# A change to a kernel

A Trainium2 kernel in raw Bass for eight cores. Each change is traced through the code before it is run; then its result is given, and at the end why.

## The inputs

The reference program's inputs, by name, type and shape, before any split over the cores:

~~~text
L0_attn_h_t: float32 [4, 1024, 128]
L0_attn_W_DQ: float32 [128, 32]
L0_attn_b_DQ: float32 [32]
L0_attn_W_UQ: float32 [32, 1024]
L0_attn_b_UQ: float32 [1024]
L0_attn_W_DKV: float32 [128, 32]
L0_attn_b_DKV: float32 [32]
L0_attn_W_UK: float32 [32, 1024]
L0_attn_b_UK: float32 [1024]
L0_attn_W_UV: float32 [32, 1024]
L0_attn_b_UV: float32 [1024]
L0_attn_W_QR: float32 [32, 256]
L0_attn_b_QR: float32 [256]
L0_attn_W_KR: float32 [128, 32]
L0_attn_b_KR: float32 [32]
L0_attn_W_O: float32 [1024, 128]
L0_attn_b_O: float32 [128]
L0_ffn_wqkv: float32 [2, 128, 1536]
L0_ffn_q_scale: float32 [2, 64]
L0_ffn_k_scale: float32 [2, 64]
L0_ffn_wo: float32 [2, 512, 128]
L0_ffn_ln_g: float32 [2, 128]
L0_ffn_ln_b: float32 [2, 128]
L0_ffn_w1: float32 [2, 128, 682]
L0_ffn_b1: float32 [2, 682]
L0_ffn_w2: float32 [2, 341, 128]
L0_ffn_b2: float32 [2, 128]
L0_c: float32 [4, 128]
L0_wmod: float32 [128, 768]
~~~

## The kernel

This version passes the check below. Parts that the changes do not touch are left out, as marked.

~~~python
from contextlib import ExitStack
import numpy as np
import concourse.bass as bass
from concourse import mybir
ALU = mybir.AluOpType
ACT = mybir.ActivationFunctionType
AX = mybir.AxisListType
F32 = mybir.dt.float32
F16 = mybir.dt.float16
BF16 = mybir.dt.bfloat16
P = 128
B, S, D = 4, 1024, 128
NCORES = 8
T, NT = 116, 5
NQ = T * NT
LT, OWN, LEAD = 5, 576, 4
TR, NR = 112, 4
NX = LT + NR
# ... lines 19 to 21 left out
H, DK, DC, DR = 8, 128, 32, 32
# ... lines 23 to 26 left out
QSPLIT = (slice(0, 4 * T), slice(4 * T, NQ))
# ... lines 28 to 32 left out
NQB = 3
SPLIT = 3 * DC
DEPTH, LH, LD, WIN = 2, 8, 64, 64
HALO = DEPTH * (WIN + 2)
assert OWN + TR * NR == S and NQ == OWN + LEAD and 2 * OWN + LEAD >= S + HALO and TOKENS == OWN + WIN
INNER = LH * LD
PAIRS = LH // 2
LOC_SCALE = 8.0
HID = D * 4 * 2 // 3
FC = 3
FCW = [P, P, HID - 2 * P]
FPAD = FC * P
NORM_FLOOR2 = 1e-24
# ... lines 46 to 64 left out
        self.data = ctx.enter_context(nc.psum_tensor(name, [P, width], F32))
# ... lines 66 to 79 left out
def latent_keys(nc, g):
    with ExitStack() as ctx:
        sb, sem = g.sba, g.sem
# ... lines 83 to 95 left out
        lnv, newton, rstd = sb("lnv", [P, NX]), sb("newton1", [P, 4, NX]), sb("rstd", [P, NX])
# ... lines 97 to 100 left out
        rows = lambda i: slice(0, P if i < LT else TR)
# ... lines 102 to 122 left out
            sp.dma_start(g.brow[:, :], g.d["brow"][0].partition_broadcast(P)).then_inc(g.mla_in, 16)
            for l in range(DEPTH):
                sp.dma_start(g.ffn[:, l], g.d["ffn"][l]).then_inc(g.ffn_in, 16)
            sp.dma_start(g.rope[:, :, :, :], g.d["rope"]).then_inc(g.ffn_in, 16)
            sp.dma_start(g.mask[:, :, :], g.d["mask"]).then_inc(g.ffn_in, 16)
            sp.dma_start(g.ident_bf[:, :], g.d["ident_bf"]).then_inc(g.ffn_in, 16)
        @block.gpsimd
        def _(pool):
            fills = [(g.k2[LAT:P, :], 0.0), (g.k2[LAT:LAT + 1, :], 1.0), (g.q2[LAT:P, :, :], 0.0)]
            fills += [(part, 0.0) for part in (g.hT[LD:P, :, 0:1], g.gT[LD:P, :, 0:1], g.kT[:, :, :, 0:WIN], g.v_mix[0:WIN, 0, :])]
            fills += [(g.hid[FCW[2] // 32 * 32:P, 2, :], 1.0), (g.mean_w[:, :], 1.0 / D)]
            g.fills = len(fills) + 1
            for n, (part, value) in enumerate(fills):
                pool.memset(part, value).then_inc(g.filled, 1)
                pool.wait_ge(g.filled, n + 1)
            pool.wait_ge(early_in, 16)
            pool.tensor_scalar(g.edge[:, :], ident, ec("flag")[:, 0:1], None, ALU.mult).then_inc(g.filled, 1)
        @block.vector
        def _(dve):
            dve.memset(g.eps[:, :], EPS).then_inc(eps_set, 1)
            dve.memset(g.ln_shift[:, :], 0.5 * LN_SHIFT * float(np.log(2)))
# ... lines 144 to 146 left out
            def statistics(k):
                dve.wait_ge(x_in[k], 16)
                for i in GROUPS[k]:
                    dve.bn_stats(stats[rows(i), i, :], x(i)).then_inc(stat_done, 1)
                for n, i in enumerate(GROUPS[k]):
                    dve.wait_ge(stat_done, 2 * GROUPS[k].start + n + 1)
                    dve.bn_aggr(mv[rows(i), i, :], stats[rows(i), i, :]).then_inc(stat_done, 1)
            def deviations(k):
                cols = slice(GROUPS[k].start, GROUPS[k].stop)
                var, raw, half, prod = (newton[:, i, cols] for i in range(4))
                dve.wait_ge(stat_done, 2 * GROUPS[k].stop)
                dve.tensor_scalar(var, mv[:, cols, 1], EPS, None, ALU.add)
                dve.wait_ge(rstd_raw, k + 1)
                dve.scalar_tensor_tensor(out=half, in0=raw, scalar=-0.5, in1=raw, op0=ALU.mult, op1=ALU.mult).then_inc(rstd_step, 1)
                dve.wait_ge(rstd_step, 3 * k + 1)
                dve.tensor_tensor(prod, half, var, ALU.mult).then_inc(rstd_step, 1)
                dve.wait_ge(rstd_step, 3 * k + 2)
                dve.scalar_tensor_tensor(out=rstd[:, cols], in0=prod, scalar=1.5, in1=raw, op0=ALU.add, op1=ALU.mult).then_inc(rstd_step, 1)
# ... lines 165 to 171 left out
            def normalise(k):
                dve.wait_ge(rstd_step, 3 * k + 3)
                for i in GROUPS[k]:
                    dve.tensor_scalar(xn[rows(i), i, :], x(i), mv[rows(i), i, 0:1], rstd[rows(i), i:i + 1],
# ... lines 176 to 202 left out
        def _(act):
# ... lines 204 to 207 left out
            def deviations(k):
# ... lines 209 to 213 left out
                act.activation(newton[:, 1, cols], lnv[:, cols], ACT.Exp, scale=-0.5).then_inc(rstd_raw, 1)
# ... lines 215 to 252 left out
        def _(pe):
# ... lines 254 to 259 left out
            def turn(k):
# ... lines 261 to 295 left out
HEAD_AT = dict(
# ... lines 297 to 301 left out
    rows=((7.31,), (14.10,), (24.00,), (34.11,), (44.94,), (53.02,), (62.98,), (72.30,)),
    place=((7.22,), (20.96,), (27.85,), (39.90,), (48.79,), (59.78,), (68.81,), (74.09,)),
    score=((8.45, 8.75, 10.40, 10.70, 11.14, 11.44, 12.59, 12.89, 13.01, 13.61), (18.33, 18.34, 18.65, 18.66, 19.50, 21.39, 21.40, 22.60, 22.61, 25.61), (26.18, 26.19, 28.50, 28.80, 29.10, 30.97, 32.90, 33.20, 35.30, 35.59), (35.89, 36.06, 36.69, 37.85, 39.43, 40.44, 40.45, 42.75, 43.07, 43.65), (46.69, 47.29, 47.59, 47.60, 48.55, 48.86, 50.76, 52.26, 53.00, 53.01), (56.49, 57.36, 57.37, 58.10, 58.71, 58.86, 58.99, 60.14, 62.44, 65.48), (65.98, 67.88, 68.41, 69.34, 69.35, 71.26, 71.56, 71.96, 72.06, 72.37), (76.05, 76.06, 77.24, 77.83, 77.93, 77.94, 79.93, 79.94, 79.96, 79.97)),
    exp=((9.55, 9.68, 9.98, 9.99, 11.78, 13.28, 14.18, 15.68, 19.17, 21.35), (21.36, 21.37, 21.38, 24.35, 27.35, 27.36, 27.37, 27.51, 27.82, 28.15), (30.14, 30.15, 30.16, 30.17, 30.18, 30.19, 33.02, 33.03, 40.80, 42.20), (42.21, 42.22, 42.23, 42.68, 42.69, 42.98, 43.38, 45.48, 47.09, 48.59), (48.84, 48.85, 51.84, 53.34, 53.35, 53.36, 54.44, 54.45, 54.48, 60.38), (61.18, 61.19, 61.20, 61.21, 63.47, 63.48, 63.49, 63.50, 67.51, 68.82), (68.83, 68.84, 68.85, 69.12, 69.13, 69.14, 69.15, 69.16, 70.62, 75.55), (75.56, 77.45, 78.95, 78.96, 78.97, 78.98, 84.65, 84.66, 86.05, 93.25)),
    weigh=((10.71, 10.72, 13.80, 13.81, 14.40, 15.00, 15.01, 19.15), (19.16, 20.30, 20.31, 21.06, 24.01, 24.02, 25.31, 27.52), (30.67, 33.22, 34.10, 34.90, 35.29, 35.86, 36.83, 36.84), (37.13, 37.14, 42.73, 43.64, 43.74, 45.74, 45.75, 45.84), (47.80, 47.81, 52.49, 54.70, 54.71, 55.29, 55.30, 58.37), (58.70, 63.68, 63.69, 63.70, 63.71, 64.28, 64.29, 68.54), (68.76, 71.66, 72.26, 72.27, 72.28, 72.29, 72.67, 76.45), (77.92, 78.72, 78.94, 79.95, 80.14, 80.15, 80.16, 80.44)),
    sum=((19.25, 23.85), (28.47, 29.27, 29.28), (37.55, 37.56, 37.57), (46.34, 47.56, 47.79), (58.47, 62.74), (68.75, 72.68), (77.23, 78.93), (81.95, 81.96, 81.97, 81.98, 86.25, 86.26)),
    invert=((24.77,), (32.50,), (37.29,), (50.24,), (68.55,), (79.82,), (89.46,), (103.68,)),
    divide=((30.53,), (33.92,), (45.11,), (52.53,), (69.64,), (83.77,), (100.97,), (108.09,)))
# ... lines 310 to 331 left out
NSB, NOB = 2, 2
# ... lines 333 to 350 left out
def latent_heads(nc, g):
    with ExitStack() as ctx:
        sb, sem = g.sba, g.sem
# ... lines 354 to 376 left out
        lnv, raw, var, half, prod = (sb(n, [P, LT]) for n in ("lnv2", "raw2", "var2", "half2", "prod2"))
# ... lines 378 to 411 left out
        def _(pe):
# ... lines 413 to 419 left out
            def max_scores(u, t):
# ... lines 421 to 427 left out
                of = q1[:, u % NQB, t * T:(t + 1) * T]
# ... lines 429 to 474 left out
            def sum_weights(u, n):
# ... lines 476 to 480 left out
                of = sums[:, u % 2, n, :] if len(part) > 1 else probs[:, part[0], :]
# ... lines 482 to 532 left out
        def _(act):
# ... lines 534 to 548 left out
            def exps(u, c):
# ... lines 550 to 559 left out
                if tile is None:
                    out, of = probs[:, tiles[0]:tiles[-1] + 1, QSPLIT[1]], bank_s[n % NSB][:, 0:4 * T].rearrange("p (t n) -> p t n", n=T)
                else:
                    out, of = probs[:, tile, QSPLIT[0]], bank_s[n % NSB][:, 0:4 * T]
                act.activation(out, of, ACT.Exp).then_inc(exp_done, 1)
            def place_maxima(u):
                pair = pair_of["rows", u]
                pair.wait_full(act, ("rows", u))
                if u == 0:
                    act.wait_ge(g.filled, g.fills)
# ... lines 570 to 580 left out
            def deviations(i):
# ... lines 582 to 585 left out
                act.activation(raw[:, tiles], lnv[:, tiles], ACT.Exp, scale=-0.5).then_inc(rstd_raw, 1)
# ... lines 587 to 589 left out
        def _(dve):
# ... lines 591 to 604 left out
            def maximum(u, t):
# ... lines 606 to 612 left out
            def divide(u):
                dve.wait_ge(inverted, u + 1)
                head = slice(u % STACK * DC, (u % STACK + 1) * DC)
                for j in range(4):
                    rows = slice(DC * j, DC * (j + 1))
# ... lines 618 to 632 left out
            def rows_of(i):
# ... lines 634 to 646 left out
                dve.tensor_scalar(var[:, tiles], g.mv2[:, tiles, 1], EPS, None, ALU.add)
# ... lines 648 to 651 left out
                dve.scalar_tensor_tensor(out=half[:, tiles], in0=raw[:, tiles], scalar=-0.5, in1=raw[:, tiles], op0=ALU.mult, op1=ALU.mult).then_inc(rstd_step, 1)
                dve.wait_ge(rstd_step, 3 * i + 1)
                dve.tensor_tensor(prod[:, tiles], half[:, tiles], var[:, tiles], ALU.mult).then_inc(rstd_step, 1)
                dve.wait_ge(rstd_step, 3 * i + 2)
                dve.scalar_tensor_tensor(out=g.rstd2[:, tiles], in0=prod[:, tiles], scalar=1.5, in1=raw[:, tiles], op0=ALU.add, op1=ALU.mult).then_inc(rstd_step, 1)
# ... lines 657 to 669 left out
            run(dict(low0=lambda: low_keys(0), low1=lambda: low_keys(1), query_lo=query_lo, reduce=maximum, bias_add=bias, values_out=latent_values,
                     invert=invert, divide=divide, add=lambda stack, i: add_output(stack, i) if stack < LAST else None))
# ... lines 672 to 674 left out
        def _(pool):
# ... lines 676 to 710 left out
            def rotary_sin(l, i):
                half = LD // 2
                for j in range(2):
                    to, of = slice(j * half, (j + 1) * half), slice((1 - j) * half, (2 - j) * half)
                    pool.tensor_tensor(g.rope_l[:, l, :, 2 + i, to], g.rope[:, :, 2 + i, to],
                                       gain[:, l, i:i + 1, of].to_broadcast([P, LT, half]), ALU.mult).then_inc(g.prepared, 1)
# ... lines 717 to 728 left out
            for u in range(H):
                if u >= 2:
                    pool.wait_ge(sum_mm, u - 1)
                for n, part in enumerate(SUMS[u]):
                    for t in part[1:]:
                        pool.wait_ge(exp_done, u * NCH + chunk_of[t] + 1)
                        wait(pool, sum_step, steps)
                        before = probs[:, t - 1, :] if t == part[1] else sums[:, u % 2, n, :]
                        pool.tensor_tensor(sums[:, u % 2, n, :], before, probs[:, t, :], ALU.add).then_inc(sum_step, 1)
                        steps += 1
# ... lines 739 to 804 stand in the diff
        self.n, self.l, self.t, self.two = n, n // LT, n % LT, n % 2
        self.own = slice(self.t * P, (self.t + 1) * P)
        self.keys = [slice(self.t * P + w * WIN, self.t * P + w * WIN + P) for w in range(2)]
class Group:
    def __init__(self, m, l, tiles):
        self.m, self.l, self.tiles = m, l, tiles
# ... lines 811 to 849 left out
def local_layers(nc, g):
    with ExitStack() as ctx:
        sb = lambda n, s, d=F32: ctx.enter_context(nc.sbuf_tensor(f"local_{n}", s, d))
        sem = lambda n: g.sem(f"local_{n}")
        ident = g.early[:, 0:P]
        sc1, a0, bank_f, sc0, bank_t, bank_p, a1, bank_o = (Bank(ctx, nc, g, f"bank_{n}") for n in ("sc1", "a0", "f", "sc0", "t", "p", "a1", "ol"))
# ... lines 856 to 862 stand in the diff
        neg_max, sums, rsum = (sb(n, [P, 2, 2, PAIRS]) for n in ("neg_max", "sums", "rsum"))
        probs, pT = sb("probs", [P, 2, 2, PAIRS, P]), sb("pT", [P, 2, 2, PAIRS, P])
        oT = sb("oT", [P, 2, PAIRS, P])
        W = GROUP_W
        cen, cen2, lnv, rstd, hn = (sb(n, [P, W]) for n in ("cen", "cen2", "lnv", "rstd", "hn"))
        gated = sb("gated", [P, D])
# ... lines 869 to 872 left out
        ssq_done, ln_done, rinv_raw_done, newton_step = (sem(n) for n in ("ssq_done", "ln_done", "rinv_raw_done", "newton_step"))
# ... lines 874 to 887 left out
        for grp in GROUPS:
            last = grp is GROUPS[-1]
            for name in ("turn_x", "mean", "var"):
                f_of[name, grp.m] = bank_t if last else bank_f
            for n in range(len(grp.shares)):
                f_of["up", grp.m, n] = (bank_t, bank_s[0])[n % 2] if last else bank_f
            f_of["down", grp.m] = bank_s[1] if last else bank_f
        for name, which in stages_in_order:
            if name in ("q", "k", "v", "proj"):
# ... lines 897 to 899 left out
            elif name in ("qT", "kT"):
                bank_t.use((name, which[0].n), 1)
            elif name == "score":
                for h in range(2):
                    bank_s[h].use(which[0].n, 1)
            elif name == "turn":
                bank_p.use((which[0].n, which[1]), 1)
            elif name == "weigh":
                bank_o.use(which[0].n, 1)
            elif name == "load":
                bank_f.use(("load", which[0]), 2)
            elif name == "shift":
                bank_f.use(("shift", which[0]), 1)
            elif name == "turn_x":
                f_of[name, which[0].m].use((name, which[0].m), 2)
            elif name in ("mean", "var", "down"):
                f_of[name, which[0].m].use((name, which[0].m), 1)
            elif name == "up":
                f_of[name, which[0].m, which[1]].use(("up", which[0].m, which[1]), len(which[0].shares[which[1]]))
# ... lines 919 to 927 left out
        def _(pe):
# ... lines 929 to 936 left out
            def load(i):
# ... lines 938 to 940 left out
                else:
                    f_of["down", LOAD_AFTER[i]].wait_read(pe, ("down", LOAD_AFTER[i]))
                bank_f.wait_free(pe, ("load", i))
                turn_rows(bank_f, tiles)
            def project(t, name, columns):
                bank = a_of[name, t.n]
                bank_f.wait_read(pe, ("load", LOAD_OF[t.n]))
# ... lines 948 to 950 left out
            def shift(l):
                pe.wait_ge(g.ffn_in, 16 * (DEPTH + 3))
                bank_f.wait_free(pe, ("shift", l))
# ... lines 954 to 956 left out
            def turn_heads(t, name, i):
                pe.wait_ge(unit_done[i], t.n + 1)
                bank_t.wait_free(pe, (name, t.n))
                for c in range(PAIRS):
                    mm = pe.transpose(bank_t.data[:, c * P:(c + 1) * P], flat(rot[:, t.two, i])[:, c * P:(c + 1) * P], ident)
                mm.then_inc(bank_t.full, 1)
            def score(t):
                bank_t.wait_read(pe, ("qT", t.n))
                bank_t.wait_read(pe, ("kT", t.n))
# ... lines 966 to 969 left out
                for p in range(PAIRS):
                    for w in range(2):
                        for h in range(2):
                            dims = slice(h * LD, (h + 1) * LD)
                            mm = pe.matmul(bank_s[h].data[w * WIN:(w + 1) * WIN, p * P:(p + 1) * P], qT[dims, t.two, p, w * WIN:(w + 1) * WIN],
                                           kT[dims, t.l, p, t.keys[w]], start=False, stop=(p == PAIRS - 1))
                            if p == PAIRS - 1 and w == 1:
                                mm.then_inc(bank_s[h].full, 1)
            def turn(t, h):
# ... lines 979 to 983 left out
            def weigh(t):
# ... lines 985 to 987 left out
                pe.wait_ge(v_shift[t.two], 32 * (t.n // 2 + 1))
# ... lines 989 to 996 left out
            def proj(t):
                bank = a_of["proj", t.n]
                bank_o.wait_read(pe, t.n)
                bank.wait_free(pe, ("proj", t.n))
# ... lines 1001 to 1003 left out
            def turn_x(grp):
                bank = f_of["turn_x", grp.m]
                a_of["proj", grp.last].wait_read(pe, ("proj", grp.last))
                bank.wait_free(pe, ("turn_x", grp.m))
                turn_rows(bank, grp.tiles)
            def mean(grp):
                bank = f_of["mean", grp.m]
                f_of["turn_x", grp.m].wait_read(pe, ("turn_x", grp.m))
                bank.wait_free(pe, ("mean", grp.m))
                pe.matmul(bank.data[:, 0:grp.w], mean_w[:, :], gT[:, grp.l, grp.own], start=True, stop=True).then_inc(bank.full, 1)
            def var(grp):
                bank = f_of["var", grp.m]
                pe.wait_ge(sq_done, grp.m + 1)
                bank.wait_free(pe, ("var", grp.m))
                pe.matmul(bank.data[:, 0:grp.w], mean_w[:, :], cen2[:, 0:grp.w], start=True, stop=True).then_inc(bank.full, 1)
            def up(grp, i):
                bank = f_of["up", grp.m, i]
                pe.wait_ge(hn_done, grp.m + 1)
                bank.wait_free(pe, ("up", grp.m, i))
# ... lines 1023 to 1026 left out
            def down(grp):
                bank = f_of["down", grp.m]
                for i in range(len(grp.shares)):
                    f_of["up", grp.m, i].wait_read(pe, ("up", grp.m, i))
                bank.wait_free(pe, ("down", grp.m))
                for n in range(len(grp.tiles)):
                    for c in range(FC):
                        mm = pe.matmul(bank.data[:, n * D:(n + 1) * D], hid[:, c, n * P:(n + 1) * P], w2(grp.l)[:, c, :],
                                       start=(c == 0), stop=(c == FC - 1))
                mm.then_inc(bank.full, 1)
            def warm_after(of, n):
                def stage(*which):
                    of(*which)
# ... lines 1040 to 1042 left out
            def warm_score(t):
                score(t)
                if t.n == 0 or t.n >= 2 * LT - 2:
                    keep_warm(pe, g, bank_p.data, 4)
            def warm_shift(l):
                keep_warm(pe, g, bank_p.data, 2)
                shift(l)
# ... lines 1050 to 1052 left out
            run(dict(load=warm_after(load, 2), q=lambda t: project(t, "q", 0), k=lambda t: project(t, "k", 1), v=warm_after(lambda t: project(t, "v", 2), 2),
                     qT=warm_after(lambda t: turn_heads(t, "qT", 0), 4), kT=warm_after(lambda t: turn_heads(t, "kT", 1), 3), shift=warm_shift, score=warm_score, turn=turn,
                     weigh=weigh, proj=proj, turn_x=warm_after(turn_x, 3), mean=warm_after(mean, 3), var=warm_after(var, 5), up=up, down=down))
        @block.scalar
        def _(act):
            def load_out(i):
                l, tiles = LOADS[i]
                n = len(tiles) * P
                bank_f.wait_full(act, ("load", i))
                act.activation(hT[0:LD, l, tiles[0] * P:tiles[0] * P + n], bank_f.data[0:LD, 0:n], ACT.Identity).then_inc(bank_f.free, 1)
            def copy_out(t, name, i):
# ... lines 1064 to 1067 left out
                act.activation(flat(qk[:, t.two, i]), bank.data[:, :], ACT.Identity).then_inc(copied[i], 1)
                act.activation(flat(sq[:, t.two, i]), bank.data[:, :], ACT.Square).then_inc(bank.free, 1)
            def v_out(t):
# ... lines 1071 to 1074 left out
            def rnorm(t):
                act.wait_ge(ssq_done, t.n + 1)
                wait(act, rinv_raw_done, t.n)
                act.activation(lnq[:, :], ssq[:, t.two].rearrange("p i h -> p (i h)"), ACT.Ln, scale=float(2 ** LN_SHIFT)).then_inc(ln_done, 1)
                act.wait_ge(ln_done, t.n + 1)
                wait(act, newton_step, (t.n - 1) * 3)
                act.activation(rinv_raw[:, t.two].rearrange("p i h -> p (i h)"), lnq[:, :], ACT.Exp, scale=-0.5, bias=g.ln_shift[:, 0:1]).then_inc(rinv_raw_done, 1)
            def qT_out(t):
                bank_t.wait_full(act, ("qT", t.n))
# ... lines 1084 to 1086 left out
                act.activation(qT[:, t.two], grid(bank_t.data[:, :]), ACT.Identity).then_inc(bank_t.free, 1)
            def exp(t, h):
# ... lines 1089 to 1093 left out
                for p in range(PAIRS):
                    ex = act.activation(probs[:, t.two, h, p, :], bank.data[:, p * P:(p + 1) * P], ACT.Exp,
                                        bias=neg_max[:, t.two, h, p:p + 1], accum_out=sums[:, t.two, h, p:p + 1])
                ex.then_inc(bank.free, 1)
            def o_out(t):
                bank_o.wait_full(act, t.n)
                if t.n >= 2:
                    a_of["proj", t.n - 2].wait_full(act, ("proj", t.n - 2))
                act.activation(flat(oT[:, t.two]), bank_o.data[:, :], ACT.Identity).then_inc(bank_o.free, 1)
            def turn_x_out(grp):
                bank = f_of["turn_x", grp.m]
                bank.wait_full(act, ("turn_x", grp.m))
                act.activation(gT[0:LD, grp.l, grp.own], bank.data[0:LD, 0:grp.w], ACT.Identity).then_inc(bank.free, 1)
            def cen2_(grp):
                bank = f_of["mean", grp.m]
                bank.wait_read(act, ("mean", grp.m))
                act.activation(cen2[:, 0:grp.w], cen[:, 0:grp.w], ACT.Square).then_inc(sq_done, 1)
            def rstd_(grp):
                bank = f_of["var", grp.m]
                bank.wait_full(act, ("var", grp.m))
                act.activation(lnv[:, 0:grp.w], bank.data[:, 0:grp.w], ACT.Ln, bias=g.eps[:, 0:1]).then_inc(bank.free, 1)
                bank.wait_read(act, ("var", grp.m))
                act.activation(rstd[:, 0:grp.w], lnv[:, 0:grp.w], ACT.Exp, scale=-0.5).then_inc(rstd_done, 1)
            def gelu(grp, i):
                bank = f_of["up", grp.m, i]
                gates = [(n, c) for n, (side, c) in enumerate(grp.shares[i]) if side]
                if grp.m > 0 and i == 0:
                    last = len(GROUPS[grp.m - 1].shares) - 1
                    f_of["up", grp.m - 1, last].wait_read(act, ("up", grp.m - 1, last))
                for n, c in gates:
                    bank.wait_full(act, ("up", grp.m, i))
# ... lines 1125 to 1128 left out
            run(dict(raw=g.raw_deviations, load_out=load_out, q_out=lambda t: copy_out(t, "q", 0), k_out=lambda t: copy_out(t, "k", 1), v_out=v_out, rnorm=rnorm,
                     qT_out=qT_out, exp=exp, o_out=o_out, turn_x_out=turn_x_out, cen2=cen2_, rstd=rstd_, gelu=gelu))
        @block.vector
        def _(dve):
            def load_shift(i):
                l, tiles = LOADS[i]
                at, n = tiles[0] * P + 1, len(tiles) * P
                bank_f.wait_full(dve, ("load", i))
                dve.tensor_copy(hT[LD:P, l, at:at + n], bank_f.data[LD:P, 0:n]).then_inc(bank_f.free, 1)
            def rotate(t, name, i):
                bank = a_of[name, t.n]
                bank.wait_read(dve, (name, t.n), but=1)
                if t.n >= 2:
                    bank_t.wait_full(dve, (name + "T", t.n - 2))
                dve.tensor_tensor(rot[:, t.two, i], bank.data[:, :].rearrange("p (h d) -> p h d", d=LD),
                                  g.rope_l[:, t.l, t.t:t.t + 1, i, :].to_broadcast([P, LH, LD]), ALU.mult).then_inc(bank.free, 1)
                wait(dve, ln_done, t.n - 1)
                dve.tensor_reduce(ssq[:, t.two, i, :], sq[:, t.two, i], AX.X, ALU.add).then_inc(ssq_raw[i], 1)
# ... lines 1147 to 1153 stand in the diff
                dve.wait_ge(rinv_raw_done, t.n + 1)
                dve.scalar_tensor_tensor(out=half, in0=raw, scalar=-0.5, in1=raw, op0=ALU.mult, op1=ALU.mult).then_inc(newton_step, 1)
                dve.wait_ge(newton_step, t.n * 3 + 1)
                dve.tensor_tensor(prod, half, both(ssq[:, t.two]), ALU.mult).then_inc(newton_step, 1)
                dve.wait_ge(newton_step, t.n * 3 + 2)
                wait(dve, unit_done[0], t.n - 1)
                dve.scalar_tensor_tensor(out=both(rinv[:, t.two]), in0=prod, scalar=1.5, in1=raw, op0=ALU.add, op1=ALU.mult).then_inc(newton_step, 1)
            def norm_k(t):
                dve.wait_ge(newton_step, t.n * 3 + 3)
                dve.wait_ge(added_done[1], t.n + 1)
                dve.tensor_tensor(rot[:, t.two, 1], rot[:, t.two, 1], rinv[:, t.two, 1, :, None].to_broadcast([P, LH, LD]),
                                  ALU.mult).then_inc(unit_done[1], 1)
            def kT_out(t):
                bank_t.wait_full(dve, ("kT", t.n))
                dve.tensor_copy(kT[:, t.l, :, WIN + t.own.start:WIN + t.own.stop], grid(bank_t.data[:, :])).then_inc(bank_t.free, 1)
            def maximum(t, h):
# ... lines 1170 to 1173 left out
                dve.tensor_reduce(neg_max[:, t.two, h, :], grid(bank.data[:, :]), AX.X, ALU.max, negate=True).then_inc(max_done[h], 1)
            def divide(t, h):
                bank_s[h].wait_read(dve, t.n)
                wait(dve, p_norm[h], t.n - 1)
                dve.reciprocal(rsum[:, t.two, h, :], sums[:, t.two, h, :]).then_inc(rsum_done[h], 1)
            def turn_out(t, h):
                bank_p.wait_full(dve, (t.n, h))
                weighed(dve, t.n - 2)
                dve.tensor_copy(flat(pT[:, t.two, h]), bank_p.data[:, :]).then_inc(bank_p.free, 1)
            def x_out(t):
                bank = a_of["proj", t.n]
                bank.wait_full(dve, ("proj", t.n))
                dve.tensor_tensor(g.r[:, t.t, :], g.r[:, t.t, :], bank.data[:, 0:D], ALU.add).then_inc(bank.free, 1)
            def turn_x_shift(grp):
                bank = f_of["turn_x", grp.m]
                bank.wait_full(dve, ("turn_x", grp.m))
                dve.tensor_copy(gT[LD:P, grp.l, grp.own.start + 1:grp.own.stop + 1], bank.data[LD:P, 0:grp.w]).then_inc(bank.free, 1)
            def shift_add(l):
                bank_f.wait_full(dve, ("shift", l))
                dve.tensor_tensor(b1(l), bank_f.data[:, 0:2 * FC], b1(l), ALU.add).then_inc(bank_f.free, 1)
            def cen_(grp):
                bank = f_of["mean", grp.m]
                bank.wait_full(dve, ("mean", grp.m))
                dve.tensor_tensor(cen[:, 0:grp.w], gT[:, grp.l, grp.own], bank.data[:, 0:grp.w], ALU.subtract).then_inc(bank.free, 1)
            def hn_(grp):
                dve.wait_ge(rstd_done, grp.m + 1)
                if grp.m > 0:
                    last = len(GROUPS[grp.m - 1].shares) - 1
                    f_of["up", grp.m - 1, last].wait_full(dve, ("up", grp.m - 1, last))
                dve.scalar_tensor_tensor(out=hn[:, 0:grp.w], in0=cen[:, 0:grp.w], scalar=col(grp.l, "lng"), in1=rstd[:, 0:grp.w],
                                         op0=ALU.mult, op1=ALU.mult).then_inc(hn_done, 1)
            def hidden(grp, i):
                bank = f_of["up", grp.m, i]
                values = [(n, c) for n, (side, c) in enumerate(grp.shares[i]) if side == 0]
                if values:
                    if grp.m > 0:
                        f_of["down", grp.m - 1].wait_full(dve, ("down", grp.m - 1))
                    for before in range(i):
                        if f_of["up", grp.m, before] is not bank:
                            f_of["up", grp.m, before].wait_read(dve, ("up", grp.m, before))
                    bank.wait_full(dve, ("up", grp.m, i))
                    if len(values) < len(grp.shares[i]):
                        bank.wait_read(dve, ("up", grp.m, i), but=len(values))
                    for n, c in values:
                        w = FCW[c]
                        dve.scalar_tensor_tensor(out=hid[0:w, c, 0:grp.w], in0=bank.data[0:w, n * grp.w:(n + 1) * grp.w], scalar=b1(grp.l)[0:w, c:c + 1],
                                                 in1=gel[0:w, c, 0:grp.w], op0=ALU.add, op1=ALU.mult).then_inc(bank.free, 1)
            def r_out(grp):
                bank = f_of["down", grp.m]
                tiles = slice(grp.tiles[0], grp.tiles[-1] + 1)
                y = bank.data[:, 0:len(grp.tiles) * D].rearrange("p (t d) -> p t d", d=D)
                bank.wait_full(dve, ("down", grp.m))
                rows = g.r if grp.l + 1 < DEPTH else g.x
                if grp.l + 1 == DEPTH:
                    dve.wait_ge(z_done, grp.tiles[-1] + 1)
                dve.tensor_tensor(rows[:, tiles, :], rows[:, tiles, :], y, ALU.add).then_inc(bank.free, 1)
            run(dict(rows=g.rows_of, load_shift=load_shift, rot_q=lambda t: rotate(t, "q", 0), rot_k=lambda t: rotate(t, "k", 1), sum_k=sum_k, newton=newton_, norm_k=norm_k,
                     kT_out=kT_out, maximum=maximum, divide=divide, turn_out=turn_out, x_out=x_out, turn_x_shift=turn_x_shift, cen=cen_, hn=hn_, shift_add=shift_add,
                     hidden=hidden, r_out=r_out))
        @block.gpsimd
        def _(pool):
            half = LD // 2
            def sin(t, i):
                pool.wait_ge(copied[i], t.n + 1)
                wait(pool, added_done[i], t.n - 1)
                for j in range(2):
                    to, of = slice(j * half, (j + 1) * half), slice((1 - j) * half, (2 - j) * half)
                    pool.tensor_tensor(rot_sin[:, t.two, i, :, to], qk[:, t.two, i, :, of],
                                       g.rope_l[:, t.l, t.t:t.t + 1, 2 + i, to].to_broadcast([P, LH, half]), ALU.mult).then_inc(sin_done[i], 1)
            def add(t, name, i):
                pool.wait_ge(sin_done[i], t.n * 2 + 2)
                a_of[name, t.n].wait_read(pool, (name, t.n))
                pool.tensor_tensor(flat(rot[:, t.two, i]), flat(rot[:, t.two, i]), flat(rot_sin[:, t.two, i]), ALU.add).then_inc(added_done[i], 1)
            def norm_q(t):
                pool.wait_ge(added_done[0], t.n + 1)
                pool.wait_ge(newton_step, t.n * 3 + 3)
                pool.tensor_tensor(rot[:, t.two, 0], rot[:, t.two, 0], rinv[:, t.two, 0, :, None].to_broadcast([P, LH, LD]), ALU.mult).then_inc(unit_done[0], 1)
            def share(t, h):
                pool.wait_ge(rsum_done[h], t.n + 1)
                pool.tensor_tensor(probs[:, t.two, h], probs[:, t.two, h], rsum[:, t.two, h, :, None].to_broadcast([P, PAIRS, P]), ALU.mult).then_inc(p_norm[h], 1)
            def gate_x(t):
                if t.l + 1 == DEPTH:
                    a_of["proj", t.n].wait_read(pool, ("proj", t.n))
# ... lines 1257 to 1260 left out
            run(dict(sin_q=lambda t: sin(t, 0), add_q=lambda t: add(t, "q", 0), sin_k=lambda t: sin(t, 1), add_k=lambda t: add(t, "k", 1),
                     norm_q=norm_q, share=share, gate_x=gate_x))
        @block.sync
        def _(sp):
            def shift_values(t):
# ... lines 1266 to 1268 left out
                sp.dma_start(v_mix[WIN:P, here, :], v_now[0:WIN, here, :]).then_inc(v_shift[t.two], 16)
                sp.dma_start(v_mix[0:WIN, after, :], v_now[WIN:P, here, :]).then_inc(v_shift[t.two], 16)
            def send(grp):
                f_of["down", grp.m].wait_read(sp, ("down", grp.m))
                for t in grp.tiles:
                    rows, to = (slice(P - WIN, P), 0) if t == 0 else (slice(0, P), t * P - WIN)
                    sp.dma_start(g.d["out"][to:to + rows.stop - rows.start], g.x[rows, t, :]).then_inc(out_sent, 16)
# ... lines 1276 to 1283 left out
def adaln_block(nc, d):
    g = Shared()
    g.d = d
    with ExitStack() as ctx:
        sb = lambda n, s, dt=F32: ctx.enter_context(nc.sbuf_tensor(n, s, dt))
        g.early = sb("early", [P, EARLY_W])
        g.ffn = sb("ffn", [P, DEPTH, FFN_W])
        g.ffn_col = lambda l, n: g.ffn[:, l, FFN[n][0]:FFN[n][0] + FFN[n][1]]
        g.rope, g.rope_l = sb("rope", [P, LT, 4, LD]), sb("rope_l", [P, DEPTH, LT, 4, LD])
        g.mask, g.ident_bf = sb("mask", [P, 2, P], BF16), sb("ident_bf", [P, P], BF16)
        g.eps, g.ln_shift, g.ones = sb("eps", [P, 1]), sb("ln_shift", [P, 1]), sb("ones", [P, P])
        g.mod = sb("mod", [P, 4, D])
        g.x, g.r = sb("x", [P, LT, D]), sb("r", [P, LT, D])
        g.mv2, g.rstd2 = sb("mv2", [P, LT, 2]), sb("rstd2", [P, LT])
        g.hT, g.gT = sb("rows_hT", [P, DEPTH, TOKENS + 1]), sb("rows_gT", [P, DEPTH, TOKENS + 1])
        g.kT = sb("kT", [P, DEPTH, PAIRS, WIN + TOKENS])
        g.v_now, g.v_mix = sb("v_now", [P, NV, INNER]), sb("v_mix", [P, NV, INNER])
        g.edge, g.mean_w, g.hid = sb("edge", [P, P]), sb("mean_w", [P, P]), sb("hid", [P, FC, GROUP_W])
        g.sem = lambda n: ctx.enter_context(nc.semaphore(n))
        g.mla_in, g.ffn_in, g.filled, g.prepared, g.rows_ready = (g.sem(n) for n in ("mla_vo_in", "ffn_in", "filled", "prepared", "rows_ready"))
        g.wq_lo, g.cq_lo, g.k_lo, g.k2_done, g.k3_done = (g.sem(n) for n in ("wq_lo", "cq_lo", "k_lo", "k2_done", "k3_done"))
# ... lines 1305 to 1336 left out
def kernel(**inputs):
# ... lines 1338 to 1345 left out
    rows = lambda v, n=P: np.concatenate([v, np.zeros((n - len(v),) + v.shape[1:], np.float32)])
    wdown = np.concatenate([at["W_DKV"], at["W_KR"], at["W_DKV"], at["W_KR"]] + [at["W_DQ"]] * 3, axis=1)
    bkv = np.concatenate([at["b_DKV"], at["b_KR"], at["b_DKV"], at["b_KR"]])[:, None]
    early = lambda b, flag: cat(eye, a["c"][b][:, None], a["wmod"][:, :2 * D], wdown, bkv, rows(np.tile(at["b_DQ"], 3)[:, None]), np.tile(at["b_DKV"], (P, 1)), flag[:, None])
# ... lines 1350 to 1358 left out
    def layer(l):
        w1 = np.concatenate([chunks(ff["w1"][l][:, :HID]), chunks(ff["w1"][l][:, HID:])], axis=1)
        b1 = np.concatenate([chunks(ff["b1"][l][None, :HID]), chunks(ff["b1"][l][None, HID:])], axis=1)
        w2 = rows(np.concatenate([ff["w2"][l], ff["b2"][l][None]]), FPAD)
# ... lines 1363 to 1386 left out
~~~

## The check

Each version is built for the chip and then run in the instruction-level simulator with its race detector on. The run must end, and the outputs must be finite and agree with the reference within bounds. A version can fail by a data race, a semaphore race, a deadlock, NaN or inf, wrong values, a read of memory that it has not written, or a refusal by the build. The simulator fills memory that was never written with NaN and refuses most reads of bytes that still belong to an earlier tile.

## Change 1, to the kernel above

~~~diff
--- before.py
+++ after.py
@@ -739,66 +739,66 @@
                     if (u, n) in spare:
                         spare[u, n]()
 TILE_AT = dict(
-    q=(0.83, 7.47, 12.79, 20.34, 26.50, 51.53, 73.32, 78.55, 93.09, 100.09),
-    k=(-0.11, 9.43, 12.65, 24.55, 31.84, 55.65, 75.98, 82.56, 93.95, 103.54),
-    v=(6.65, 10.56, 14.37, 26.23, 38.50, 58.54, 77.85, 86.12, 97.77, 102.48),
-    q_out=(1.70, 6.64, 15.99, 24.71, 29.43, 54.00, 73.79, 80.20, 97.60, 101.07),
-    k_out=(3.57, 8.23, 14.58, 25.40, 32.62, 54.05, 74.57, 83.40, 98.89, 109.53),
-    v_out=(4.92, 11.83, 19.66, 27.85, 40.99, 64.71, 78.52, 89.32, 99.24, 110.14),
-    rot_q=(2.46, 8.77, 15.68, 23.45, 32.99, 53.97, 75.96, 82.43, 97.18, 101.29),
-    rot_k=(4.18, 10.70, 17.75, 24.93, 37.31, 55.78, 77.56, 84.83, 98.70, 109.76),
-    sin_q=(-13.04, 15.96, 26.02, 35.77, 41.60, 55.13, 75.32, 84.14, 96.98, 103.81),
-    sin_k=(4.53, 10.54, 12.36, 32.77, 46.42, 57.67, 78.20, 85.41, 97.85, 107.96),
-    add_q=(7.01, 18.15, 27.70, 38.17, 44.78, 57.36, 79.67, 84.88, 98.23, 107.16),
-    add_k=(9.62, 16.84, 25.69, 36.54, 48.57, 58.58, 79.86, 91.29, 101.34, 110.37),
-    sum_k=(7.07, 11.29, 19.36, 27.12, 38.56, 58.71, 77.64, 88.32, 100.66, 110.93),
-    rnorm=(8.02, 13.02, 19.04, 27.23, 38.22, 59.92, 79.43, 88.65, 104.20, 112.12),
-    newton=(8.33, 13.63, 22.16, 29.06, 40.03, 61.83, 81.44, 88.66, 104.64, 112.83),
-    norm_q=(9.33, 22.09, 29.07, 38.49, 44.83, 60.48, 80.78, 88.11, 106.95, 110.17),
-    norm_k=(13.31, 18.63, 28.11, 42.87, 50.84, 62.43, 82.79, 92.99, 105.50, 114.29),
-    qT=(11.12, 24.25, 29.71, 41.44, 50.34, 63.99, 85.99, 90.76, 110.32, 113.93),
-    kT=(13.51, 15.66, 27.25, 43.83, 51.79, 61.45, 82.80, 91.34, 107.41, 114.00),
-    qT_out=(11.03, 27.09, 30.74, 40.88, 52.38, 66.33, 85.86, 91.10, 111.92, 114.40),
-    kT_out=(13.95, 20.11, 30.79, 45.17, 53.43, 65.87, 84.33, 93.48, 108.15, 115.84),
-    score=(13.66, 26.22, 32.63, 46.43, 57.21, 65.24, 88.13, 95.72, 111.90, 116.56),
-    weigh=(26.65, 35.97, 44.43, 59.05, 70.52, 80.31, 102.75, 108.74, 121.99, 125.78),
-    o_out=(32.64, 37.63, 48.21, 62.06, 71.03, 81.39, 108.23, 113.31, 124.21, 130.89),
-    proj=(34.44, 40.77, 48.29, 64.87, 71.54, 82.32, 111.10, 112.08, 125.56, 127.53),
-    x_out=(34.76, 44.25, 49.47, 69.25, 72.92, 84.60, 113.08, 113.38, 124.54, 129.41),
-    gate_x=(36.46, 36.70, 42.29, 72.37, 77.42, 91.71, 115.89, 116.94, 125.66, 126.43))
+    q=(-0.67, 7.47, 12.91, 20.34, 26.50, 51.53, 73.32, 78.95, 92.49, 100.09),
+    k=(0.19, 7.93, 10.50, 22.05, 31.44, 55.05, 75.48, 82.32, 94.76, 103.54),
+    v=(6.65, 9.86, 14.07, 25.83, 38.50, 58.54, 77.85, 86.12, 97.77, 103.25),
+    q_out=(1.70, 6.94, 15.99, 20.81, 27.63, 53.70, 73.79, 80.60, 96.20, 101.07),
+    k_out=(3.57, 8.23, 14.58, 25.81, 31.92, 54.85, 74.57, 83.70, 97.09, 109.43),
+    v_out=(4.92, 11.83, 19.96, 27.85, 40.99, 67.71, 78.52, 89.02, 102.27, 109.13),
+    rot_q=(-2.90, 8.77, 16.60, 23.75, 32.19, 53.98, 75.96, 83.59, 96.38, 101.29),
+    rot_k=(2.58, 10.30, 14.75, 24.83, 36.51, 55.08, 76.56, 84.83, 98.10, 110.16),
+    sin_q=(-14.54, 14.16, 24.62, 33.66, 42.60, 55.13, 75.32, 84.14, 96.98, 103.81),
+    sin_k=(4.83, 10.44, 13.86, 34.27, 47.92, 57.67, 78.20, 85.41, 97.85, 107.96),
+    add_q=(7.01, 18.95, 29.70, 33.97, 44.78, 57.36, 79.67, 84.88, 98.23, 107.46),
+    add_k=(8.12, 16.84, 25.69, 38.57, 48.27, 58.58, 79.86, 90.29, 100.54, 110.37),
+    sum_k=(7.07, 12.79, 16.86, 26.02, 38.56, 57.08, 79.08, 87.52, 100.66, 110.53),
+    rnorm=(8.02, 13.82, 19.04, 27.23, 38.22, 58.99, 79.43, 86.05, 104.20, 113.22),
+    newton=(8.33, 13.63, 22.16, 28.76, 40.03, 61.83, 81.44, 88.36, 104.64, 112.83),
+    norm_q=(9.33, 22.89, 30.27, 34.99, 44.83, 64.28, 81.58, 88.11, 106.95, 110.17),
+    norm_k=(13.31, 18.63, 27.21, 42.87, 51.74, 62.43, 83.09, 92.99, 105.50, 113.99),
+    qT=(9.92, 20.43, 31.21, 41.74, 50.04, 62.49, 85.69, 90.86, 109.52, 113.63),
+    kT=(10.80, 15.96, 27.75, 43.53, 52.63, 61.45, 82.20, 91.34, 106.21, 114.00),
+    qT_out=(10.63, 25.80, 29.94, 40.88, 52.38, 65.33, 85.86, 90.50, 110.42, 115.99),
+    kT_out=(13.95, 20.11, 29.99, 45.17, 53.83, 64.87, 84.33, 93.48, 108.15, 115.84),
+    score=(13.66, 26.22, 31.73, 45.53, 55.71, 64.64, 87.93, 95.72, 111.10, 116.86),
+    weigh=(26.25, 35.97, 45.23, 59.85, 71.02, 79.01, 102.15, 108.34, 120.58, 125.78),
+    o_out=(34.14, 39.13, 47.21, 62.06, 71.03, 81.39, 104.84, 113.61, 128.01, 130.89),
+    proj=(34.44, 39.98, 47.29, 62.59, 71.54, 82.33, 110.32, 113.58, 125.56, 127.93),
+    x_out=(35.06, 44.55, 49.77, 68.95, 72.92, 84.60, 112.78, 113.88, 125.94, 127.84),
+    gate_x=(30.86, 37.10, 44.59, 70.07, 76.42, 92.21, 121.29, 121.30, 125.36, 126.73))
 HALF_AT = dict(
-    maximum=((17.60, 18.77), (26.47, 27.27), (34.71, 35.83), (45.94, 46.66), (58.16, 58.18), (66.85, 69.12), (89.84, 90.56), (97.50, 98.61), (112.93, 113.57), (118.67, 119.67)),
-    exp=((16.52, 17.89), (27.10, 28.00), (34.33, 34.34), (48.41, 49.19), (58.47, 59.89), (68.17, 72.82), (89.96, 94.08), (100.79, 101.36), (114.05, 118.17), (120.48, 121.56)),
-    divide=((18.02, 22.28), (29.08, 32.14), (37.78, 40.32), (49.42, 51.24), (60.22, 60.72), (69.37, 72.70), (93.23, 94.86), (100.28, 102.74), (114.34, 118.88), (121.03, 122.43)),
-    share=((23.18, 23.31), (30.38, 34.26), (38.78, 39.11), (51.00, 57.26), (59.52, 65.10), (67.98, 73.21), (93.03, 96.27), (103.90, 104.78), (110.94, 122.19), (122.33, 123.43)),
-    turn=((21.03, 25.72), (30.80, 34.01), (40.34, 42.26), (54.41, 57.42), (60.17, 65.74), (72.43, 76.06), (96.02, 100.07), (103.04, 103.58), (118.76, 119.83), (122.48, 125.13)),
-    turn_out=((22.97, 24.02), (33.54, 34.72), (41.58, 45.12), (54.01, 59.33), (62.72, 67.40), (72.97, 78.59), (97.55, 99.83), (103.98, 106.68), (119.32, 121.47), (123.32, 124.47)))
+    maximum=((18.55, 18.56), (25.42, 26.32), (34.41, 35.83), (45.46, 46.91), (56.48, 57.09), (66.85, 68.82), (89.84, 90.56), (96.60, 97.20), (112.93, 113.87), (119.47, 119.48)),
+    exp=((17.32, 17.89), (26.70, 29.60), (34.33, 34.34), (48.21, 48.51), (58.47, 60.79), (68.17, 73.12), (89.96, 94.08), (100.27, 100.28), (114.35, 118.17), (120.48, 121.16)),
+    divide=((19.43, 22.28), (29.38, 31.84), (37.78, 41.12), (48.62, 52.88), (60.22, 60.72), (69.37, 72.70), (93.23, 94.56), (98.88, 100.24), (114.34, 115.88), (120.43, 123.23)),
+    share=((23.98, 23.99), (33.08, 33.96), (38.78, 38.79), (51.80, 57.26), (59.52, 64.50), (67.98, 73.21), (94.53, 96.27), (102.70, 105.58), (110.94, 122.59), (123.03, 123.83)),
+    turn=((20.73, 25.72), (29.61, 34.01), (39.97, 43.26), (54.41, 58.92), (59.87, 62.89), (72.43, 76.06), (97.52, 100.07), (103.04, 104.38), (118.46, 118.73), (120.59, 125.53)),
+    turn_out=((22.97, 24.82), (33.54, 34.72), (43.17, 45.12), (53.97, 57.38), (63.52, 65.85), (72.77, 79.18), (97.86, 100.13), (104.28, 106.68), (119.62, 121.47), (123.32, 124.47)))
 GROUP_AT = dict(
-    turn_x=(38.07, 50.71, 75.04, 93.17, 112.40, 128.53),
-    turn_x_out=(36.85, 52.64, 74.18, 94.42, 115.69, 133.40),
-    turn_x_shift=(36.13, 51.44, 73.87, 94.93, 113.58, 130.76),
-    mean=(39.36, 52.32, 76.93, 95.51, 116.33, 128.92),
-    cen=(38.98, 55.68, 76.78, 95.33, 116.20, 131.66),
-    cen2=(38.39, 55.03, 75.73, 98.78, 119.65, 134.01),
-    var=(39.87, 57.60, 77.61, 96.75, 118.89, 132.07),
-    rstd=(40.40, 55.80, 78.21, 99.18, 120.83, 135.60),
-    hn=(43.32, 60.63, 80.08, 99.85, 122.04, 132.18),
-    down=(49.73, 71.31, 90.63, 111.04, 133.25, 140.91),
-    r_out=(50.31, 72.25, 90.61, 110.13, 135.59, 145.35))
+    turn_x=(38.07, 50.71, 75.04, 91.99, 113.93, 128.53),
+    turn_x_out=(36.85, 52.64, 74.18, 94.42, 116.79, 133.40),
+    turn_x_shift=(36.53, 51.44, 73.57, 93.73, 114.38, 129.26),
+    mean=(39.66, 52.62, 76.93, 94.75, 116.33, 128.92),
+    cen=(39.78, 52.89, 76.48, 95.03, 116.70, 131.36),
+    cen2=(38.39, 54.13, 75.73, 98.48, 118.85, 134.01),
+    var=(39.87, 57.60, 78.01, 96.45, 118.59, 132.27),
+    rstd=(39.20, 56.10, 78.21, 99.18, 121.13, 135.60),
+    hn=(43.32, 57.91, 79.88, 98.95, 122.84, 131.38),
+    down=(48.73, 71.31, 90.63, 111.90, 133.25, 137.81),
+    r_out=(47.31, 72.25, 91.41, 113.43, 141.29, 149.85))
 SHARE_AT = dict(
-    up=((42.39, 48.05), (60.04, 63.62, 69.67), (81.50, 85.44, 87.58), (102.11, 104.38), (123.61, 125.79, 131.55), (132.38, 134.04, 134.51)),
-    gelu=((45.64, 55.75), (61.84, 67.48, 74.27), (82.37, 84.61, 96.58), (106.97, 107.38), (129.57, 131.04, 132.15), (137.54, 140.71, 142.71)),
-    hidden=((45.99, 47.21), (63.04, 66.38, 68.75), (80.10, 88.00, 89.16), (102.31, 108.24), (123.62, 127.44, 135.01), (135.98, 139.83, 140.08)))
+    up=((43.39, 45.95), (59.05, 62.12, 69.67), (81.50, 85.44, 87.58), (102.11, 104.39), (123.61, 125.79, 129.45), (132.38, 132.95, 134.81)),
+    gelu=((45.64, 61.75), (61.84, 67.18, 75.77), (81.57, 85.42, 93.58), (104.83, 109.98), (129.57, 131.04, 132.15), (137.54, 139.91, 148.71)),
+    hidden=((39.69, 45.81), (60.94, 65.78, 67.85), (81.40, 85.00, 89.26), (96.31, 108.24), (126.62, 128.44, 132.91), (133.68, 136.83, 137.38)))
 LOAD_AT = dict(
-    load=(-11.12, 4.55, 11.50, 50.62, 71.61, 91.16),
-    load_out=(0.81, 3.69, 15.37, 49.45, 73.14, 91.30),
-    load_shift=(-6.79, 4.19, 16.30, 50.49, 72.57, 93.24))
+    load=(-12.62, 6.45, 11.10, 50.62, 71.61, 91.16),
+    load_out=(1.11, 4.49, 16.00, 50.95, 73.14, 91.70),
+    load_shift=(-8.29, 2.28, 18.64, 50.49, 72.57, 93.24))
 ROWS_AT = dict(
-    rows=(-4.60, 6.40),
-    raw=(1.50, 6.20))
+    rows=(-4.60, 3.80),
+    raw=(1.50, 5.40))
 SHIFT_AT = dict(
-    shift=(7.60, 9.90),
-    shift_add=(7.90, 11.80))
+    shift=(7.60, 8.90),
+    shift_add=(7.10, 11.50))
 HIDDEN_GROUPS = [[(0,), (1, 2), (3, 4)], [(0,), (1, 2), (3, 4)]]
 class Tile:
     def __init__(self, n):
@@ -856,7 +856,8 @@
         bank_a, bank_s = (a0, a1), (sc0, sc1)
         hT, gT, kT, v_now, v_mix, mean_w, hid, edge = g.hT, g.gT, g.kT, g.v_now, g.v_mix, g.mean_w, g.hid, g.edge
         qk, sq = sb("qk", [P, 2, 2, LH, LD]), sb("sq", [P, 2, 2, LH, LD])
-        ssq, lnq, rinv_raw = sb("ssq", [P, 2, 2, LH]), sb("lnq", [P, 2 * LH]), sb("rinv_raw", [P, 2, 2, LH])
+        ssq_rows, lnq, rinv_raw = sb("ssq", [P, 2, 3 * 7]), sb("lnq", [P, 2 * LH]), sb("rinv_raw", [P, 2, 2, LH])
+        ssq = ssq_rows[:, :, 0:2 * LH].rearrange("p n (i h) -> p n i h", i=2)
         newton, rinv = sb("newton", [P, 2, 2 * LH]), sb("rinv", [P, 2, 2, LH])
         rot, rot_sin = sb("rot", [P, 2, 2, LH, LD]), sb("rot_sin", [P, 2, 2, LH, LD])
         qT = sb("qT", [P, 2, PAIRS, P])
@@ -1147,7 +1148,8 @@
             def sum_k(t):
                 for i in range(2):
                     dve.wait_ge(ssq_raw[i], t.n + 1)
-                dve.tensor_scalar(ssq[:, t.two], ssq[:, t.two], NORM_FLOOR2, None, ALU.max).then_inc(ssq_done, 1)
+                to, of = (ssq_rows[:, t.two, :].rearrange("p (a b) -> p a b", a=a) for a in (7, 3))
+                dve.tensor_scalar(to, of, NORM_FLOOR2, None, ALU.max).then_inc(ssq_done, 1)
             def newton_(t):
                 both = lambda a: a.rearrange("p i h -> p (i h)")
                 raw, half, prod = both(rinv_raw[:, t.two]), newton[:, 0, :], newton[:, 1, :]
~~~

### Trace

1. Hunks, in the diff's order.
 - `TILE_AT`, `HALF_AT`, `GROUP_AT`, `SHARE_AT`, `LOAD_AT`, `ROWS_AT` and `SHIFT_AT` get new times. They set the order of the local stages on each engine, and through `stages_in_order` the order of bank uses.
 - The `ssq` allocation becomes `ssq_rows`, `[P, 2, 21]`. `ssq` is now a view of columns 0 to 15 as `[P, 2, 2, 8]`.
 - `sum_k` now reads and writes `ssq_rows[:, t.two, :]`, the output as 7 by 3 and the input as 3 by 7. Semaphore `ssq_done` is unchanged.

2. First the times around the statistics. `rotate(t)` writes `ssq[:, t.two, i, :]`, and tile t-2 used the same slot. `newton_(t-2)` reads it on the same engine. Newton times 8.33, 40.03 and 88.36 (tiles 0, 4, 7) precede `rot_q` 16.60, 75.96 and 101.29 (tiles 2, 6, 9). The Ln read on ScalarE is covered by `wait(dve, ln_done, t.n - 1)`. For t=2 this asks for 1, which is tile 0's Ln. The statistics keep their slot order.

3. Could the moved group stages close a cycle? For group 0, `hn` stands at 43.32, `hidden` at (39.69, 45.81), `up` at (43.39, 45.95), `down` at 48.73 and `r_out` at 47.31. `hidden(0,0)` now precedes `hn(0)` on VectorE. If share 0 held a value block, `bank.wait_full(dve, ("up", 0, 0))` would wait for PE's `up`, which waits for `hn_done >= 1`, and that comes later on VectorE. Group 3 shows the same move: `hidden` 96.31 against `hn` 98.95.

4. The contents of `shares` are in left-out lines. `if values:` makes `hidden` empty for a share that holds gates alone. The passing times bear on this: `gelu(0,1)` was at 55.75, after `cen2(1)` at 55.03. `cen2(1)` waits for `cen(1)` on VectorE at 55.68, behind `r_out(0)` at 50.31. `r_out(0)` needs `down(0)`, which needs share 1 read out. So share 1 of a one-tile group has no gate, or the old version would have hung. All three gates are then in share 0. Three gates followed by three values makes `hidden(0,0)` empty; four blocks followed by two would not. The printed lines do not decide this, so it stays as a possible hang.

5. Two-tile groups keep the order: `hn(1)` 57.91 precedes `hidden(1,0)` 60.94, `hn(4)` 122.84 precedes 126.62, and `hn(5)` 131.38 precedes 133.68. On PE, `down(0)` at 48.73 precedes `load(3)` at 50.62, whose wait names a group's `down`; `r_out(0)` at 47.31 on VectorE waits for no later load. `gate_x(6)` at 121.29 and `gate_x(7)` at 121.30 follow `x_out` 112.78 and 113.88. The last two groups' `r_out` at 141.29 and 149.85 stand after `gate_x(9)` at 126.73, on another engine. Nothing else found here forms a cycle.

6. Slot order of the halves: `maximum(0)` is at (18.55, 18.56), `divide(0)` at (19.43, 22.28), and `turn_out(0)` at (22.97, 24.82). For tile 4 they stand at (56.48, 57.09), (60.22, 60.72) and (63.52, 65.85), and for tile 9 at (119.47, 119.48), (120.43, 123.23) and (123.32, 124.47). Each stage keeps its explicit bank waits, with counts rebuilt from the new order.

7. The allocation: 2 * 21 * 4 = 168 bytes against 128 before, a growth of 40 bytes. The view `0:2 * LH` covers columns 0 to 15, with i=0 at 0 to 7 and i=1 at 8 to 15. `newton_` flattens `ssq[:, t.two]` to 16 contiguous elements, matching its other operands. `rnorm` does the same. The old uses see the same values.

8. Operands of `sum_k`: `(a b)` with a=7 gives output `[P, 7, 3]`, and with a=3 gives input `[P, 3, 7]`. Both walk elements 0 to 20 in ascending order, so element k goes to element k. The dtype is fp32, both are in SBUF, and partitions come from dim 0. Is in-place operation broken by a two-port mode? The Trainium skill, VectorE performance modes, says 2x-2p needs outermost dims both even or odd and equal. Even a split would be element on itself. The counts agree at 21. Whether the builder also wants equal shapes is not shown; the Trainium skill's write-count rule is met.

9. Who writes columns 16 to 20? The tensor is new under the name `ssq_rows`, and no unprinted line can name it, since unchanged lines compiled without that name. The printed writer before the first `sum_k` is `dve.tensor_reduce(ssq[:, t.two, i, :], ...)`. For t=0 it writes slot 0, columns 0 to 7 and then 8 to 15. For t=1 it writes slot 1, the same columns. The fills in `latent_keys` name `g.` buffers only, and this tensor is local.

10. Then `sum_k(0)`, waiting for `ssq_raw[0] >= 1` and `ssq_raw[1] >= 1`, reads all 21 columns of slot 0. Columns 16 to 20 have had no write through this tensor. `sum_k(1)` does the same on slot 1. `sum_k(2)` reads what `sum_k(0)` left there.

11. Do these elements reach an output? No reader takes columns 16 to 20 except `sum_k`, so finite results would be unaffected whatever the max yields. The fault would be the read itself. If the address lies in memory that an earlier phase released after writing it, the bytes are finite and old; if not, they are the simulator's NaN. The placement depends on `g.sba`, which is left out. Neither case gives the pad a proper writer.

12. Synchronisation of the pad: only VectorE touches it through this tensor, tile after tile, in slot `t.two`. Between `sum_k(0)` and `sum_k(2)` lie the chain through `ssq_done`, Ln, Exp and newton steps, so no race arises there.

13. Ranking: the read of ten never-written columns (five per slot) occurs at the first two `sum_k` calls on every schedule. The possible hang of step 4 and a possible shape refusal rest on unseen lines. A pass would need the simulator to tolerate the pad, or the pad to fall on old finite data. The forecast is a failure at the first `sum_k` by reading memory that nothing wrote.

Verdict before the run: it reads memory that it has not written, or goes out of bounds (chance of passing: 42 in 100).

### Result

The version read memory that it had not written, or went out of bounds.

~~~text
RuntimeError: Attempt to read data for sbuf tensor local_ssq (id: 78) accessed memory that's potentially conflicting with
  - mla_vo (line 1310, 
~~~

## Trying a fix

Steps 9, 10 and 13 found it: `local_ssq` in the message is `ssq_rows`, whose pad columns 16 to 20 `sum_k` reads unwritten, on bytes left from `mla_vo` (line 1310; the text is cut there). Each slot's pad needs one write; `rotate`'s `ssq_raw[0]` can carry it.

~~~diff
--- before.py
+++ after.py
@@ -1145,4 +1145,6 @@
                                   g.rope_l[:, t.l, t.t:t.t + 1, i, :].to_broadcast([P, LH, LD]), ALU.mult).then_inc(bank.free, 1)
                 wait(dve, ln_done, t.n - 1)
+                if t.n < 2 and i == 0:
+                    dve.memset(ssq_rows[:, t.two, 2 * LH:3 * 7], 0.0)
                 dve.tensor_reduce(ssq[:, t.two, i, :], sq[:, t.two, i], AX.X, ALU.add).then_inc(ssq_raw[i], 1)
             def sum_k(t):
~~~

Tiles 0 and 1 each fill their slot's five pad columns before the reduction whose `ssq_raw[0]` increment `sum_k` awaits; the unsignalled write of `var` in `latent_keys` is covered by a later increment in the same way. Later tiles read the pad that `sum_k` left two tiles earlier, ordered through `ln_done`. No count or allocation changes. The unequal shapes, or the moved group stages of step 4, may still hide a fault, but a pass is more likely. Chance of passing: 84 in 100.

The patched version passed the check.

The pass bears out the missing write as the fault, and it shows that no second fault stopped the check; the patched version was not run on a chip. The patch cures it: each slot's pad now holds 0.0 before the first read, and no wait or part of the change is given up. It costs two small VectorE fills. The `t.n < 2 and i == 0` guard was not tested alone.

## Why change 1 failed

The simulator refuses most reads of bytes that still belong to an earlier tensor; the rule comes from the check's text. Before the change `sum_k` read only the 16 columns of a slot that the two `dve.tensor_reduce` calls had written, so none of its bytes lacked a writer.

For this fault only the checker objects: the max works element by element, the flattened order is 0 to 20 on both sides, and no printed reader other than `sum_k` takes the pad. No chip run is shown.

The trace in hindsight. Steps 9 and 10 decided it, on printed lines. Step 11 has no support for "The placement depends on `g.sba`": this tensor comes from `nc.sbuf_tensor(f"local_{n}", s, d)`. Step 11's two cases, old finite bytes or NaN, miss that the simulator refuses most reads of an earlier tensor's bytes. Step 13 is false in saying a pass could come if the pad were "to fall on old finite data": it fell on such a tensor's bytes and the read was refused, as the check states. Step 4's possible hang rested on left-out `shares` contents; the patched version keeps the same times and ends, so neither that hang nor a refusal of the 7 by 3 and 3 by 7 shapes occurs in the build and the simulator.

To carry over. When a buffer is widened and an instruction reads the added columns, list who writes them, through the tensor or any view of it, before that first read, and treat old bytes of a released tensor as unwritten.
